# A change to a kernel

A Trainium2 kernel in Tile. Each change is traced through the code before it is run; then its result is given, and at the end why.

## The inputs

From the reference program:

~~~python
kernel_name = 'mk_rec_standalone_d1_rec_9f20fc'
def setup_inputs(seed: int = 0):
    np.random.seed(seed)
    _w = jnp.asarray
    def _rec_inputs():
        import jax
        import jax.numpy as jnp
        _rk = jax.random.key(seed)
        r_sparse_embedding = -9.29491e-06 + 0.100016 * jax.random.normal(jax.random.fold_in(_rk, 1), (1024, 39, 64), jnp.float32)
        return r_sparse_embedding
    r_sparse_embedding = _rec_inputs()
    def _L0_rec_setup():
        import jax, jax.numpy as jnp
        import numpy as np
        B, F, E = (2048, 39, 64)
        HID = [64, 64, 64]
        def _cin_layer(Xk, X0, W, b):
            O = W.shape[0]
            Hk, Fdim = (Xk.shape[1], X0.shape[1])
            Wr = W.reshape(O, Hk, Fdim)
            return jnp.einsum('bhe,bfe,ohf->boe', Xk, X0, Wr) + b[None, :, None]
        key = jax.random.key(seed)
        ks = jax.random.split(key, 10)
        x = jax.random.normal(ks[0], (B, F, E), dtype=jnp.float32) * 0.1
        in0, in12 = (F * F, F * HID[0])
        W0 = jax.random.normal(ks[1], (HID[0], in0), dtype=jnp.float32) * 0.02
        b0 = jnp.zeros((HID[0],), dtype=jnp.float32)
        W1 = jax.random.normal(ks[2], (HID[1], in12), dtype=jnp.float32) * 0.02
        b1 = jnp.zeros((HID[1],), dtype=jnp.float32)
        W2 = jax.random.normal(ks[3], (HID[2], in12), dtype=jnp.float32) * 0.02
        b2 = jnp.zeros((HID[2],), dtype=jnp.float32)
        fc_w = jax.random.normal(ks[4], (1, sum(HID)), dtype=jnp.float32) * 0.05
        fc_b = jnp.zeros((1,), dtype=jnp.float32)
        return {'sparse_embedding': x, 'W0': W0, 'b0': b0, 'W1': W1, 'b1': b1, 'W2': W2, 'b2': b2, 'fc_w': fc_w, 'fc_b': fc_b}
    _L0_rec_all = _L0_rec_setup()
    _L0_rec_in = {k: v for k, v in _L0_rec_all.items() if k in ('W0', 'b0', 'W1', 'b1', 'W2', 'b2', 'fc_w', 'fc_b', )}
    del _L0_rec_all
    return {
        "r_sparse_embedding": r_sparse_embedding,
        "L0_rec_W0": _L0_rec_in["W0"],
        "L0_rec_b0": _L0_rec_in["b0"],
        "L0_rec_W1": _L0_rec_in["W1"],
        "L0_rec_b1": _L0_rec_in["b1"],
        "L0_rec_W2": _L0_rec_in["W2"],
        "L0_rec_b2": _L0_rec_in["b2"],
        "L0_rec_fc_w": _L0_rec_in["fc_w"],
        "L0_rec_fc_b": _L0_rec_in["fc_b"],
    }
~~~

## The kernel

This version passes the check below.

~~~python
from contextlib import ExitStack
import concourse.bass as bass
import concourse.tile as tile
from concourse import mybir
from concourse._compat import with_exitstack
F32 = mybir.dt.float32
I32 = mybir.dt.int32
AF = mybir.ActivationFunctionType
ALU = mybir.AluOpType
AX = mybir.AxisListType
B, F, E, H = 1024, 39, 64, 64
FH = F * H
FT = F + 1
NG = 3
K = NG * F
NX = 128 - K
NT = 5
STEP = (0, 2, 2, 3, 1)
BASE = (0, 35, 11, 1, 17)
OFFSET = (0, 1, 3, 2, -1)
ONLY = 9
PAIRS = ((0, 1), (0, 2), (3, 1), (3, 2), (0, 4), (3, 4))
NPAIR = len(PAIRS)
SQUARE = 32
NCHUNK = NPAIR + 2
MM = 512
SUB = 1024
BLK = 2048
NA = 10
NQ = NA // 2
NW = 20
BB = BLK // E
SB = SUB // E
NBLK = B // BB
NTAB = 3
U_STEPS = ((10, -29), (20, -8), (23, -2), (25, -36), (28, 32))
V_STEPS = ((0, -3), (20, 6), (25, 33), (28, -35), (31, -39))
def label(i, row):
    if row < K:
        return (row % F + BASE[i] + STEP[i] * (row // F)) % F
    e = row - K
    if i == NT - 1 and e < ONLY:
        return F
    return 3 * e + (e >= ONLY) + (e > ONLY) + OFFSET[i]
def small_labels(r):
    u = 4 + r + 2 * min(r, 23) + sum(by for at, by in U_STEPS if r >= at)
    return u, u + sum(by for at, by in V_STEPS if r >= at)
def split(labels, taken):
    rows = []
    for row, ab in enumerate(labels):
        key = tuple(sorted(ab))
        if key not in taken:
            taken.add(key)
            rows.append((row, *ab))
    runs = []
    while rows:
        n = 1
        if len(rows) > 1:
            by = [y - x for x, y in zip(rows[0], rows[1])]
            kind = (rows[0][1] == rows[0][2], rows[0][2] == F)
            while (
                n < len(rows)
                and by[0] == 1
                and by[1] > 0
                and by[2] == (0 if kind[1] else by[1])
                and [y - x for x, y in zip(rows[n - 1], rows[n])] == by
                and (rows[n][1] == rows[n][2], rows[n][2] == F) == kind
            ):
                n += 1
        row, p, q = rows[0]
        runs.append((row, n, p, q, by[1] if n > 1 else 1, by[2] if n > 1 else 1))
        rows = rows[n:]
    return runs
_taken = set()
RUNS = [
    split([(label(i, row), label(k, row)) for row in range(128)], _taken) for i, k in PAIRS
]
RUNS.append(split([small_labels(r) for r in range(SQUARE)], _taken))
RUNS.append(split([(small_labels(r)[0], F) for r in range(SQUARE)], _taken))
assert _taken == {(a, b) for a in range(F) for b in range(a, FT)}
assert max(2 * s + b for s, b in zip(STEP, BASE)) <= F
@with_exitstack
def cin_kernel(ctx: ExitStack, tc: tile.TileContext, x, w0t, b0, w1, b1, w2, b2, fc_w, fc_b, out):
    nc = tc.nc
    PSUM = bass.MemoryType.PSUM
    DRAM = bass.MemoryType.DRAM
    const = ctx.enter_context(tc.tile_pool(name="const", bufs=1))
    dram = ctx.enter_context(tc.tile_pool(name="dram", bufs=1, space=DRAM))
    prods = ctx.enter_context(tc.tile_pool(name="prods", bufs=4))
    psum = ctx.enter_context(tc.tile_pool(name="psum", bufs=8, space=PSUM))
    ctx.enter_context(tc.manual_schedule())
    xv = x.rearrange("b f e -> f b e")
    xd = [dram.tile([2 * FT, BLK], F32, name=f"xd{k}") for k in range(NTAB)]
    xh = [dram.tile([F, SUB], F32, name=f"xh{k}") for k in range(2)]
    def bank(name):
        return psum.tile([128, MM], F32, name=name, tag="po")
    def load(n, engine=nc.sync):
        first = n % 2 * FT
        engine.dma_start(
            xd[n // 2 % NTAB][first : first + F].rearrange("f (b e) -> f b e", e=E),
            xv[:, n * BB : (n + 1) * BB, :],
        )
    def gather_rows(dst, table, k):
        nc.gpsimd.indirect_dma_start(
            dst, None, table, bass.IndirectOffsetOnAxis(ap=lists[:, k : k + 1], axis=0)
        )
    def roll(n, tiles=range(NT)):
        for i in tiles:
            k = n % 2 * NT + i
            gather_rows(rt[n % 2][:, i], xd[n // 2 % NTAB][: FT if k < NT else 2 * FT], k)
    def roll_small(n):
        table = xd[n // 2 % NTAB].rearrange("f (t c) -> (f t) c", c=SUB)
        for k, dst in enumerate((ut, vt)):
            gather_rows(dst[n // 2 % 2], table, 2 * NT + k)
    wa = const.tile([128, NCHUNK, 3 * H], F32, name="wa")
    columns = const.tile([128, 7], F32, name="columns")
    v2 = const.tile([128, 2, H], F32, name="v2")
    fc0s, b0s = columns[:, 1:2], columns[:, 3:4]
    fcb = const.tile([1, 1], F32, name="fcb")
    wfin = const.tile([H + F, 1], F32, name="wfin")
    kfin = const.tile([1, 1], F32, name="kfin")
    lists = const.tile([128, 2 * NT + 2], I32, name="lists")
    rt = [const.tile([128, NT, BLK], F32, name=f"r{k}") for k in range(2)]
    ut = [const.tile([128, SUB], F32, name=f"u{k}") for k in range(2)]
    vt = [const.tile([128, SUB], F32, name=f"v{k}") for k in range(2)]
    ones = const.tile([16, 2, 128], F32, name="ones")
    ones1 = const.tile([16, 2, 128], F32, name="ones1")
    both = const.tile([128, F * FT], F32, name="both")
    pairs = const.tile([128, NCHUNK, 128], F32, name="pairs")
    unit = const.tile([128, 128], F32, name="unit")
    def product(n, c, cols=slice(0, BLK), p=None):
        if p is None:
            p = prods.tile([128, BLK], F32, name="p", tag="p")
        if c < NPAIR:
            i, k = PAIRS[c]
            r = rt[n % 2]
            nc.vector.tensor_tensor(p[:, cols], r[:, i, cols], r[:, k, cols], ALU.mult)
        else:
            nc.vector.tensor_tensor(p[:, 0:SUB], ut[n // 2 % 2], vt[n // 2 % 2], ALU.mult)
        return p
    prep = tc.tile_pool(name="prep", bufs=1)
    with prep as prep:
        w2s = prep.tile([128, FH // 2], F32, name="w2s")
        w1s = prep.tile([128, FH // 2], F32, name="w1s")
        w0s = prep.tile([128, NW * H], F32, name="w0s")
        part = prep.tile([FT, 4 * NA, H], F32, name="part")
        fcrow = prep.tile([1, 3 * H], F32, name="fcrow")
        brow = prep.tile([1, 3 * H], F32, name="brow")
        fcrow2 = prep.tile([1, H, 2], F32, name="fcrow2")
        fc2 = prep.tile([128, H], F32, name="fc2")
        warm = prep.tile([1, 1], F32, name="warm")
        place = prep.tile([128, 1], I32, name="place")
        apart = prep.tile([128, 128], I32, name="apart")
        shifts = prep.tile([128, 3, NT], F32, name="shifts")
        steps_at = prep.tile([128, 2, 5], F32, name="steps_at")
        steps_by = prep.tile([128, 2, 5], F32, name="steps_by")
        lane = prep.tile([128, 1], I32, name="lane")
        parity = prep.tile([128, 2], I32, name="parity")
        mask = prep.tile([128, 2], F32, name="mask")
        nc.vector.memset(ones, 1.0)
        nc.vector.memset(fc2, 0.0)
        nc.vector.memset(v2, 0.0)
        nc.vector.memset(warm, 0.0)
        w0v = w0t.rearrange("b a h -> b (a h)")
        nc.sync.dma_start(fcrow, fc_w)
        for k, t in enumerate((b0, b1, b2)):
            nc.sync.dma_start(brow[:, k * H : k * H + H], t.rearrange("(o h) -> o h", o=1))
        nc.scalar.dma_start(w2s, w2.rearrange("o (s n) -> (o s) n", s=2))
        def load_half(k):
            nc.scalar.dma_start(
                xh[k].rearrange("f (b e) -> b f e", e=E), x[k * SB : (k + 1) * SB]
            )
        load_half(0)
        for s, n in enumerate((NW, F - NW)):
            nc.scalar.dma_start(
                w0s[H * s : H * s + F, 0 : n * H], w0v[:, s * NW * H : (s * NW + n) * H]
            )
        for s in range(2):
            nc.scalar.dma_start(
                w1s[H * s : H * s + H], w1[:, s * FH // 2 : (s + 1) * FH // 2]
            )
        load_half(1)
        nc.gpsimd.iota(place, pattern=[[0, 1]], base=0, channel_multiplier=1)
        nc.gpsimd.iota(apart, pattern=[[1, 128]], base=0, channel_multiplier=-1)
        nc.scalar.copy(warm, warm)
        pv = [bank("pv") for _ in range(2)]
        pt = [bank("pt") for _ in range(2)] + pv
        idle = bank("idle")
        pw = [bank("pw") for _ in range(2)]
        small = bank("small")
        def spin(n=1, cols=MM // 2):
            for _ in range(n):
                nc.tensor.matmul(
                    idle[:, 0:cols],
                    nc.const_aps.tensor(1.0, (128, 128), F32),
                    nc.const_aps.tensor(1.0, (128, cols), F32),
                    start=True,
                    stop=True,
                )
        spin(1, MM)
        tmp = prep.tile([128, 16], F32, name="tmp")
        wide = prep.tile([128, 5, NT], F32, name="wide")
        fields_of = prep.tile([128, NT], F32, name="fields_of")
        used = [0]
        def new():
            used[0] += 1
            return tmp[:, used[0] - 1 : used[0]]
        def step(x, at, by, out=None):
            out = new() if out is None else out
            nc.vector.tensor_scalar(out, x, at, by, ALU.is_ge, ALU.mult)
            return out
        def fused(out, x, scalar, y, op0, op1):
            nc.vector.scalar_tensor_tensor(out, x, scalar, y, op0, op1)
        row, j, f0, late, v, extra = (new() for _ in range(6))
        nc.vector.tensor_scalar(parity[:, 1:2], place, 1, None, ALU.bitwise_and)
        nc.gpsimd.tensor_copy(mask[:, 1:2], parity[:, 1:2])
        nc.gpsimd.tensor_scalar(mask[:, 0:1], mask[:, 1:2], -1.0, 1.0, ALU.mult, ALU.add)
        for i in range(NT):
            at = OFFSET[i] - 3 * K + (0 if i < NT - 1 else -F)
            for k, by in enumerate((STEP[i], BASE[i], at)):
                nc.gpsimd.memset(shifts[:, k, i : i + 1], float(by))
        for s in range(2):
            nc.gpsimd.tensor_copy(fcrow2[:, :, s], fcrow[:, 2 * H : 3 * H])
        one = ones[0:1, 0, 0:1]
        def turn_row(h, at, row, k):
            dst = small[h : h + H, at : at + 1]
            nc.tensor.matmul(dst, row[:, k * H : k * H + H], one, start=True, stop=True)
        nc.tensor.matmul(
            small[:, 0:1], fcrow2.rearrange("p h s -> p (h s)"), one, start=True, stop=True
        )
        for k, at in enumerate((1, 2, 4)):
            turn_row(0, at, fcrow, k)
        for k in range(2):
            turn_row(H, k + 1, fcrow, k)
        spin(1, MM)
        nc.vector.tensor_copy(row, place)
        step(row, F, 1.0, j)
        step(row, K + ONLY, 1.0, late)
        fused(j, row, 2.0 * F, j, ALU.is_ge, ALU.add)
        fused(v, row, float(K + ONLY + 1), late, ALU.is_ge, ALU.add)
        step(row, K, 1.0, extra)
        fused(f0, j, -float(F), row, ALU.mult, ALU.add)
        fused(v, row, 3.0, v, ALU.mult, ALU.add)
        nc.vector.tensor_scalar(wide[:, 0], shifts[:, 1], f0, None, ALU.add)
        nc.vector.tensor_scalar(wide[:, 3], shifts[:, 2], v, None, ALU.add)
        fused(wide[:, 1], shifts[:, 0], j, wide[:, 0], ALU.mult, ALU.add)
        nc.vector.tensor_scalar(
            wide[:, 3, NT - 1 : NT], wide[:, 3, NT - 1 : NT], late, float(F), ALU.mult, ALU.add
        )
        step(wide[:, 1], F, -float(F), wide[:, 2])
        nc.vector.tensor_tensor(wide[:, 1], wide[:, 1], wide[:, 2], ALU.add)
        nc.vector.tensor_tensor(wide[:, 4], wide[:, 3], wide[:, 1], ALU.subtract)
        fused(fields_of, wide[:, 4], extra, wide[:, 1], ALU.mult, ALU.add)
        nc.vector.tensor_copy(lists[:, 0:NT], fields_of)
        nc.vector.tensor_scalar(lists[:, NT : 2 * NT], fields_of, float(FT), None, ALU.add)
        for k, series in enumerate((U_STEPS, V_STEPS)):
            for i, (at, by) in enumerate(series):
                nc.gpsimd.memset(steps_at[:, k, i : i + 1], float(at))
                nc.gpsimd.memset(steps_by[:, k, i : i + 1], float(by))
        nc.gpsimd.memset(pairs, 0.0)
        bothv = both.rearrange("p (a b) -> p a b", b=FT)
        nc.gpsimd.memset(bothv[0:H, :, F], 0.0)
        def fill_ones(k, engine, src):
            engine.dma_start(xd[k][F::FT].rearrange("r (p c) -> p r c", c=128), src)
        fill_ones(0, nc.gpsimd, ones)
        nc.vector.tensor_scalar(fc2[:, 0::32], mask, small[:, 0:1], None, ALU.mult)
        nc.vector.tensor_scalar(unit, apart, 0, None, ALU.is_equal)
        r, most, seat, far = (new() for _ in range(4))
        both_of = prep.tile([128, 2], F32, name="both_of")
        jumps = prep.tile([128, 2], F32, name="jumps")
        nc.vector.tensor_scalar(lane, place, SQUARE - 1, None, ALU.bitwise_and)
        nc.vector.tensor_copy(r, lane)
        step(row, 32.0, 1.0, seat)
        nc.vector.tensor_scalar(steps_at, steps_at, r, None, ALU.is_le)
        nc.vector.tensor_scalar(most, r, 23.0, 2.0, ALU.min, ALU.mult)
        nc.vector.tensor_tensor(steps_at, steps_at, steps_by, ALU.mult)
        fused(seat, row, 96.0, seat, ALU.is_ge, ALU.add)
        step(row, 64.0, 2.0 * FT - 1.0, far)
        nc.vector.tensor_reduce(jumps, steps_at, AX.X, ALU.add)
        fused(most, r, 4.0, most, ALU.add, ALU.add)
        nc.vector.tensor_tensor(seat, seat, far, ALU.add)
        nc.vector.tensor_tensor(both_of[:, 0:1], most, jumps[:, 0:1], ALU.add)
        nc.vector.tensor_tensor(both_of[:, 1:2], both_of[:, 0:1], jumps[:, 1:2], ALU.add)
        nc.vector.tensor_scalar(lists[:, 2 * NT :], both_of, 2.0, seat, ALU.mult, ALU.add)
        halves = [slice(0, SUB), slice(SUB, BLK)]
        for k, cols in enumerate(halves):
            for i in range(4):
                gather_rows(rt[0][:, i, cols], xh[k], i)
            if not k:
                load(1, nc.gpsimd)
        for k, cols in enumerate(halves):
            nc.sync.dma_start(xd[0][0:F, cols], xh[k])
        roll(0, (4,))
        blocks = prep.tile([128, 2, 320], F32, name="blocks")
        w2v = w2s.rearrange("p (h f) -> p h f", f=F)
        for k in range(2):
            for u in range(2):
                f0 = u * 19 + k * 10
                nc.tensor.matmul(
                    pv[k][H * u : H * u + H, 0:320],
                    fc2,
                    w2v[:, :, f0 : f0 + 10],
                    start=True,
                    stop=True,
                )
        for s in range(2):
            for k in range(NW // 2):
                n = min(128, (F - NW * s) * H - k * 128)
                nc.tensor.transpose(
                    pw[s][0:n, k * FT : k * FT + F],
                    w0s[H * s : H * s + F, k * 128 : k * 128 + n],
                    unit[H * s : H * s + F, H * s : H * s + F],
                )
        spin(1, MM)
        for h in (0, H):
            turn_row(h, 3, brow, 0)
        for k in (1, 2):
            turn_row(0, k + 4, brow, k)
        spin()
        for k in range(2):
            nc.vector.transpose(
                blocks[:, k].rearrange("p (f h) -> p f h", h=32),
                pv[k][:, 0:320].rearrange("p (h f) -> p f h", f=10),
            )
        column = blocks.rearrange("h k (f j) -> h (k f) j", j=32)[:, :, 0]
        for s in range(2):
            rows = slice(H * s, H * s + H)
            nc.scalar.copy(v2[rows, s, F:FT], small[rows, 2:3])
        for s in range(2):
            rows = slice(H * s, H * s + H)
            nc.vector.tensor_copy(v2[rows, s, 0:20], column[0:H])
            nc.scalar.copy(v2[rows, s, 20:F], column[H:128, 1:20])
        roll_small(0)
        roll(1)
        nc.sync.dma_start(fcb, fc_b.rearrange("(p o) -> p o", o=1))
        fill_ones(2, nc.gpsimd, ones)
        copies = (nc.vector.tensor_copy, nc.scalar.copy)
        for k, (a, n) in enumerate(((0, NW), (NW, F - NW))):
            for t in range(2):
                m = (n + 1 - t) // 2
                src = pw[k][H * t : H * t + H, 0 : m * FT].rearrange("h (a b) -> h a b", b=FT)
                copies[k](bothv[0:H, a + t : a + t + 2 * m - 1 : 2, 0:F], src[:, :, 0:F])
        w1v = w1s.rearrange("o (h f) -> o h f", f=F)
        groups = [(k, min(NA * k, F - NA)) for k in range(4)]
        for k, a in groups:
            nc.tensor.matmul(
                pt[k][:, 0 : 32 * NA],
                v2.rearrange("o s b -> o (s b)"),
                w1v[:, :, a : a + NA],
                start=True,
                stop=True,
            )
        for k, a in groups:
            slots = part[:, NA * k : NA * k + NA].rearrange("b (j t) h -> b t j h", t=2)
            for s in range(2):
                copies[k % 2](
                    slots[:, :, :, 32 * s : 32 * s + 32],
                    pt[k][H * s : H * s + FT, 0 : 32 * NA].rearrange(
                        "b (h t j) -> b t j h", t=2, h=32
                    ),
                )
        turns = pw + pt[0:2]
        for k, a in groups:
            for j in range(NQ):
                nc.tensor.transpose(
                    turns[k][:, j * FT : j * FT + FT],
                    part[:, NA * k + 2 * j : NA * k + 2 * j + 2].rearrange("b a h -> b (a h)"),
                    unit[0:FT, 0:FT],
                )
        for k, a in groups:
            for t in range(2):
                lo = max(NA * k, a + NQ * t)
                n = a + NQ * t + NQ - lo
                copies[k % 2](
                    both[H:128, lo * FT : (lo + n) * FT],
                    turns[k][H * t : H * t + H, (NQ - n) * FT : NQ * FT],
                )
        spin(2, MM)
        first = [prods.tile([128, BLK], F32, name="p", tag="p") for _ in range(3)]
    def weight_rows(c):
        for at, n, a, b, sa, sb in RUNS[c]:
            out = pairs[:, c, at : at + n]
            def diagonal(p, q, sp, sq):
                at, by = p * FT + q, sp * FT + sq
                return both[:, at : at + by * (n - 1) + 1 : by]
            if b == F or a == b:
                nc.scalar.copy(out, diagonal(a, b, sa, sb))
            else:
                nc.vector.tensor_tensor(
                    out, diagonal(a, b, sa, sb), diagonal(b, a, sb, sa), ALU.add
                )
    def spread(c):
        for n in (SQUARE, 2 * SQUARE):
            nc.scalar.copy(pairs[:, c, n : 2 * n], pairs[:, c, 0:n])
    turned = []
    def weight_turn(c):
        place = len(turned) % 4 * 128
        if not place:
            tr = bank("tr")
        else:
            tr = turned[-1]
        turned.append(tr)
        nc.tensor.transpose(tr[:, place : place + 128], pairs[:, c], unit)
        nc.scalar.copy(wa[:, c, 0 : 2 * H], tr[:, place : place + 2 * H])
        nc.scalar.copy(wa[:, c, 2 * H :], tr[:, place : place + H])
    work = ctx.enter_context(tc.tile_pool(name="work", bufs=2))
    sums = const.tile([H + F, B], F32, name="sums")
    po, g = {}, {}
    def open_block(n):
        if n not in po:
            po[n] = [bank("po") for _ in range(BLK // MM)]
    def multiply(n, c, p, quarters=range(BLK // MM)):
        open_block(n)
        for m in quarters:
            side = m % 2 * H
            nc.tensor.matmul(
                po[n][m],
                wa[:, c, side : side + 2 * H],
                p[:, bass.ts(m, MM)],
                start=n % 2 == 0 and c == 0,
                stop=n % 2 == 1 and c == NPAIR - 1,
            )
    def join(n, p):
        open_block(n + 1)
        def tiles(t, side):
            rows = slice(SQUARE * t, SQUARE * t + SQUARE)
            return rows, po[n + t // 2][2 * t % 4 + side]
        for side in range(2):
            for t in range(4):
                for half in range(2):
                    rows, dst = tiles(t, side)
                    at = (side + half) * H
                    nc.tensor.matmul(
                        dst[half * H : half * H + H],
                        wa[rows, NPAIR, at : at + H],
                        p[rows, bass.ts(side, MM)],
                        start=t >= 2,
                        stop=t < 2 and half == side,
                    )
        for t in range(4):
            for side in range(2):
                rows, dst = tiles(t, side)
                half = (1 - side) * H
                nc.tensor.matmul(
                    dst[half : half + H],
                    wa[rows, NPAIR + 1, H : 2 * H],
                    ut[n // 2 % 2][rows, bass.ts(side, MM)],
                    start=False,
                    stop=t < 2,
                )
    def fields(n):
        g[n] = []
        for m in range(BLK // SUB):
            gt = work.tile([H + F, SUB], F32, name="g", tag="g")
            nc.scalar.copy(gt[H : H + F], rt[n % 2][0:F, 0, bass.ts(m, SUB)])
            g[n].append(gt)
    def finish_bank(n, m, z):
        one, other = slice(m % 2 * H, m % 2 * H + H), slice((m + 1) % 2 * H, (m + 1) % 2 * H + H)
        nc.scalar.activation(z[one], po[n][m][other], AF.Identity, bias=fc0s[other])
        at = bass.ts(m % 2, MM)
        return lambda: nc.vector.scalar_tensor_tensor(
            g[n][m // 2][0:H, at], po[n][m][one], b0s[one], z[one], ALU.add, ALU.mult
        )
    def finish(n):
        z = [work.tile([128, MM], F32, name="z", tag="z") for _ in range(BLK // SUB)]
        then = [finish_bank(n, m, z[m // 2]) for m in range(BLK // MM)]
        for m in range(BLK // MM):
            then[m]()
            if m % 2:
                b_at = n * BB + m // 2 * SB
                nc.vector.tensor_reduce(
                    sums[:, b_at : b_at + SB],
                    g[n][m // 2].rearrange("p (b e) -> p b e", e=E),
                    AX.X,
                    ALU.add,
                )
    def finish_quarter(n, m):
        z = work.tile([128, MM], F32, name="z", tag="z")
        finish_bank(n, m, z)()
        b_at = n * BB + m * MM // E
        nc.vector.tensor_reduce(
            sums[:, b_at : b_at + MM // E],
            g[n][m // 2][:, bass.ts(m % 2, MM)].rearrange("p (b e) -> p b e", e=E),
            AX.X,
            ALU.add,
        )
    def last_weights(pk):
        fc1, fc2, b1c, b2c = (columns[0:H, at : at + 1] for at in (2, 4, 5, 6))
        nc.tensor.matmul(pk[0:F, 0:1], v2[0:H, 0, 0:F], b1c, start=True, stop=True)
        nc.tensor.matmul(pk[0:1, 1:2], b1c, fc1, start=True, stop=False)
        nc.tensor.matmul(pk[0:1, 1:2], b2c, fc2, start=False, stop=True)
        nc.vector.memset(wfin[0:H], 1.0)
        nc.scalar.copy(wfin[H : H + F], pk[0:F, 0:1])
        nc.scalar.activation(kfin, pk[0:1, 1:2], AF.Identity, bias=fcb, scale=float(E))
    AHEAD = 4
    TAIL = 2
    steps = []
    for n in range(0, NBLK, 2):
        steps += [(n, c) for c in range(NPAIR + 1)] + [(n + 1, c) for c in range(NPAIR)]
    over = {at: n for at, (n, c) in enumerate(steps) if c == NPAIR - n % 2}
    p = {}
    for k, (n, c) in enumerate(steps[:3]):
        p[n, c] = first[k]
        if k != 1:
            weight_rows(c)
        if not k:
            weight_turn(c)
            spin()
            spin(1, MM // 4)
        if k < 2:
            for m in range(2):
                product(n, c, slice(m * MM, (m + 1) * MM), p[n, c])
                if not k and not m:
                    weight_rows(steps[1][1])
        else:
            product(n, c, halves[0], p[n, c])
    nc.scalar.copy(columns[0:H, 1:7], small[0:H, 1:7])
    nc.scalar.copy(columns[H:128, 1:4], small[H:128, 1:4])
    for n, c in steps[:3]:
        product(n, c, halves[1], p[n, c])
    n, c = steps[3]
    weight_rows(c)
    p[n, c] = product(n, c)
    for k, (n, c) in enumerate(steps[:3]):
        multiply(n, c, p[n, c], (0,))
        if k < 2:
            weight_turn(steps[k + 1][1])
        multiply(n, c, p[n, c], (1,))
    for at, (n, c) in enumerate(steps[:-TAIL]):
        if c == 0 and 2 <= n and n + 4 < NBLK:
            load(n + 4)
        quarters = range(BLK // MM)
        if at < 3:
            quarters = quarters[2:]
        if at < NPAIR and at > 1:
            multiply(n, c, p[n, c], quarters[:1])
            weight_turn(steps[at + 1][1])
            if at == NPAIR - 1:
                weight_turn(NPAIR + 1)
            quarters = quarters[1:]
        if c == NPAIR:
            join(n, p.pop((n, c)))
        else:
            multiply(n, c, p.pop((n, c)), quarters)
        if not at:
            fields(0)
            nc.scalar.copy(ones1, ones)
            fill_ones(1, nc.sync, ones1)
            for k in (2, 3):
                load(k)
        if at == NPAIR - 2:
            weight_rows(NPAIR + 1)
            for k in (NPAIR, NPAIR + 1):
                spread(k)
        if at == NPAIR + 3:
            last_weights(bank("pk"))
        if at - 1 in over:
            finish(over[at - 1])
            fields(over[at - 1] + 1)
        if at + AHEAD < len(steps):
            n, c = steps[at + AHEAD]
            if at + AHEAD <= NPAIR:
                weight_rows(c)
            p[n, c] = product(n, c)
            if c == NPAIR - 1 and n + 2 < NBLK:
                roll(n + 2)
                if n % 2 == 0:
                    roll_small(n + 2)
                if n < 2:
                    load(n + 4, nc.gpsimd)
    for m in range(BLK // MM):
        for n, c in steps[-TAIL:]:
            multiply(n, c, p[n, c], (m,))
        finish_quarter(NBLK - 1, m)
    y = const.tile([1, B], F32, name="y")
    outv = out.rearrange("b o -> o b")
    done = B - MM // E
    for lo, hi in ((0, MM), (MM, done), (done, B)):
        py = bank("py")[0:1, 0 : hi - lo]
        nc.tensor.matmul(py, wfin, sums[:, lo:hi], start=True, stop=True)
        if hi < B:
            nc.scalar.activation(y[:, lo:hi], py, AF.Identity, bias=kfin)
        else:
            nc.vector.tensor_scalar(y[:, lo:hi], py, kfin, None, ALU.add)
    nc.scalar.dma_start(outv[:, 0:done], y[:, 0:done])
    nc.sync.dma_start(outv[:, done:B], y[:, done:B])
def kernel(
    r_sparse_embedding,
    L0_rec_W0,
    L0_rec_b0,
    L0_rec_W1,
    L0_rec_b1,
    L0_rec_W2,
    L0_rec_b2,
    L0_rec_fc_w,
    L0_rec_fc_b,
):
    import numpy as np
    import concourse.bacc as bacc
    from concourse.bass_utils import run_bass_kernel_spmd
    ins = {
        "x": r_sparse_embedding,
        "w0t": np.asarray(L0_rec_W0).reshape(H, F, F).transpose(2, 1, 0),
        "b0": L0_rec_b0,
        "w1": L0_rec_W1,
        "b1": L0_rec_b1,
        "w2": L0_rec_W2,
        "b2": L0_rec_b2,
        "fc_w": L0_rec_fc_w,
        "fc_b": L0_rec_fc_b,
    }
    nc = bacc.Bacc("TRN2", target_bir_lowering=False, num_devices=1)
    arrays, args = {}, []
    for name, a in ins.items():
        a = np.ascontiguousarray(a)
        arrays[f"in_{name}"] = a
        args.append(
            nc.dram_tensor(f"in_{name}", a.shape, mybir.dt.from_np(a.dtype), kind="ExternalInput").ap()
        )
    args.append(nc.dram_tensor("out_y", (B, 1), F32, kind="ExternalOutput").ap())
    with tile.TileContext(nc) as tc:
        cin_kernel(tc, *args)
    r = run_bass_kernel_spmd(nc, [arrays], core_ids=[0])
    return r.results[0]["out_y"]
~~~

## The check

Each version is built for the chip and then run in the instruction-level simulator with its race detector on. The run must end, and the outputs must be finite and agree with the reference within bounds. A version can fail by a data race, a semaphore race, a deadlock, NaN or inf, wrong values, a read of memory that it has not written, or a refusal by the build. The simulator fills memory that was never written with NaN and refuses most reads of bytes that still belong to an earlier tile. Tile gives a tile its slot at its first write; tiles of one tag take their slots in the order in which the code first writes them, while other ready work may be reordered; a deadlock over slots is found when the kernel is built.

## Change 1, to the kernel above

~~~diff
--- before.py
+++ after.py
@@ -28,7 +28,8 @@
 BLK = 2048
 NA = 10
 NQ = NA // 2
-NW = 20
+NW = 3
+NF = F // NW
 BB = BLK // E
 SB = SUB // E
 NBLK = B // BB
@@ -113,9 +114,9 @@
         for k, dst in enumerate((ut, vt)):
             gather_rows(dst[n // 2 % 2], table, 2 * NT + k)
     wa = const.tile([128, NCHUNK, 3 * H], F32, name="wa")
-    columns = const.tile([128, 7], F32, name="columns")
+    columns = const.tile([128, 6], F32, name="columns")
     v2 = const.tile([128, 2, H], F32, name="v2")
-    fc0s, b0s = columns[:, 1:2], columns[:, 3:4]
+    fc0s, b0s = columns[:, 1:2], columns[:, 2:3]
     fcb = const.tile([1, 1], F32, name="fcb")
     wfin = const.tile([H + F, 1], F32, name="wfin")
     kfin = const.tile([1, 1], F32, name="kfin")
@@ -142,11 +143,13 @@
     with prep as prep:
         w2s = prep.tile([128, FH // 2], F32, name="w2s")
         w1s = prep.tile([128, FH // 2], F32, name="w1s")
-        w0s = prep.tile([128, NW * H], F32, name="w0s")
+        w0s = prep.tile([NW * F, NF * H], F32, name="w0s")
         part = prep.tile([FT, 4 * NA, H], F32, name="part")
         fcrow = prep.tile([1, 3 * H], F32, name="fcrow")
         brow = prep.tile([1, 3 * H], F32, name="brow")
-        fcrow2 = prep.tile([1, H, 2], F32, name="fcrow2")
+        fcrow2 = prep.tile([1, 2, H, 2], F32, name="fcrow2")
+        brow2 = prep.tile([1, 1, H, 2], F32, name="brow2")
+        twice = prep.tile([128, H, 2], F32, name="twice")
         fc2 = prep.tile([128, H], F32, name="fc2")
         warm = prep.tile([1, 1], F32, name="warm")
         place = prep.tile([128, 1], I32, name="place")
@@ -161,28 +164,25 @@
         nc.vector.memset(fc2, 0.0)
         nc.vector.memset(v2, 0.0)
         nc.vector.memset(warm, 0.0)
-        w0v = w0t.rearrange("b a h -> b (a h)")
         nc.sync.dma_start(fcrow, fc_w)
         for k, t in enumerate((b0, b1, b2)):
             nc.sync.dma_start(brow[:, k * H : k * H + H], t.rearrange("(o h) -> o h", o=1))
-        nc.scalar.dma_start(w2s, w2.rearrange("o (s n) -> (o s) n", s=2))
         def load_half(k):
             nc.scalar.dma_start(
                 xh[k].rearrange("f (b e) -> b f e", e=E), x[k * SB : (k + 1) * SB]
             )
         load_half(0)
-        for s, n in enumerate((NW, F - NW)):
-            nc.scalar.dma_start(
-                w0s[H * s : H * s + F, 0 : n * H], w0v[:, s * NW * H : (s * NW + n) * H]
-            )
-        for s in range(2):
-            nc.scalar.dma_start(
-                w1s[H * s : H * s + H], w1[:, s * FH // 2 : (s + 1) * FH // 2]
-            )
+        nc.scalar.dma_start(w2s, w2.rearrange("o (s n) -> (o s) n", s=2))
+        nc.scalar.dma_start(w0s, w0t.rearrange("b (s a) h -> (b s) (a h)", s=NW))
+        nc.scalar.dma_start(w1s, w1.rearrange("o (s n) -> (o s) n", s=2))
         load_half(1)
         nc.gpsimd.iota(place, pattern=[[0, 1]], base=0, channel_multiplier=1)
         nc.gpsimd.iota(apart, pattern=[[1, 128]], base=0, channel_multiplier=-1)
         nc.scalar.copy(warm, warm)
+        nc.scalar.copy(
+            pairs.rearrange("p c n -> p (c n)"),
+            nc.const_aps.tensor(0.0, (128, NCHUNK * 128), F32),
+        )
         pv = [bank("pv") for _ in range(2)]
         pt = [bank("pt") for _ in range(2)] + pv
         idle = bank("idle")
@@ -197,7 +197,7 @@
                     start=True,
                     stop=True,
                 )
-        spin(1, MM)
+        spin(2, MM)
         tmp = prep.tile([128, 16], F32, name="tmp")
         wide = prep.tile([128, 5, NT], F32, name="wide")
         fields_of = prep.tile([128, NT], F32, name="fields_of")
@@ -219,20 +219,29 @@
             at = OFFSET[i] - 3 * K + (0 if i < NT - 1 else -F)
             for k, by in enumerate((STEP[i], BASE[i], at)):
                 nc.gpsimd.memset(shifts[:, k, i : i + 1], float(by))
-        for s in range(2):
-            nc.gpsimd.tensor_copy(fcrow2[:, :, s], fcrow[:, 2 * H : 3 * H])
+        for k, series in enumerate((U_STEPS, V_STEPS)):
+            for i, (at, by) in enumerate(series):
+                nc.gpsimd.memset(steps_at[:, k, i : i + 1], float(at))
+                nc.gpsimd.memset(steps_by[:, k, i : i + 1], float(by))
+        bothv = both.rearrange("p (a b) -> p a b", b=FT)
+        nc.gpsimd.memset(bothv[0:H, :, F], 0.0)
         one = ones[0:1, 0, 0:1]
+        def double(dst, src):
+            for s in range(2):
+                nc.gpsimd.tensor_copy(dst[:, :, :, s].rearrange("p k h -> p (k h)"), src)
+        def turn(dst, row):
+            nc.tensor.matmul(dst, row, one, start=True, stop=True)
         def turn_row(h, at, row, k):
-            dst = small[h : h + H, at : at + 1]
-            nc.tensor.matmul(dst, row[:, k * H : k * H + H], one, start=True, stop=True)
-        nc.tensor.matmul(
-            small[:, 0:1], fcrow2.rearrange("p h s -> p (h s)"), one, start=True, stop=True
-        )
-        for k, at in enumerate((1, 2, 4)):
-            turn_row(0, at, fcrow, k)
-        for k in range(2):
-            turn_row(H, k + 1, fcrow, k)
-        spin(1, MM)
+            turn(small[h : h + H, at : at + 1], row[:, k * H : k * H + H])
+        def turn_twice(at, row, k):
+            turn(small[:, at : at + 1], row[:, k].rearrange("p h s -> p (h s)"))
+        double(fcrow2, fcrow[:, H : 3 * H])
+        turn_twice(0, fcrow2, 1)
+        turn_twice(6, fcrow2, 0)
+        for h in (0, H):
+            turn_row(h, 1, fcrow, 0)
+        turn_row(0, 4, fcrow, 2)
+        spin(1, MM // 2)
         nc.vector.tensor_copy(row, place)
         step(row, F, 1.0, j)
         step(row, K + ONLY, 1.0, late)
@@ -253,18 +262,17 @@
         fused(fields_of, wide[:, 4], extra, wide[:, 1], ALU.mult, ALU.add)
         nc.vector.tensor_copy(lists[:, 0:NT], fields_of)
         nc.vector.tensor_scalar(lists[:, NT : 2 * NT], fields_of, float(FT), None, ALU.add)
-        for k, series in enumerate((U_STEPS, V_STEPS)):
-            for i, (at, by) in enumerate(series):
-                nc.gpsimd.memset(steps_at[:, k, i : i + 1], float(at))
-                nc.gpsimd.memset(steps_by[:, k, i : i + 1], float(by))
-        nc.gpsimd.memset(pairs, 0.0)
-        bothv = both.rearrange("p (a b) -> p a b", b=FT)
-        nc.gpsimd.memset(bothv[0:H, :, F], 0.0)
         def fill_ones(k, engine, src):
             engine.dma_start(xd[k][F::FT].rearrange("r (p c) -> p r c", c=128), src)
         fill_ones(0, nc.gpsimd, ones)
+        nc.vector.tensor_scalar(unit, apart, 0, None, ALU.is_equal)
+        for h in (0, H):
+            rows = slice(h, h + H)
+            nc.vector.tensor_copy(
+                twice[rows], unit[rows, rows].unsqueeze(2).to_broadcast([H, H, 2])
+            )
         nc.vector.tensor_scalar(fc2[:, 0::32], mask, small[:, 0:1], None, ALU.mult)
-        nc.vector.tensor_scalar(unit, apart, 0, None, ALU.is_equal)
+        nc.vector.tensor_scalar(v2[:, :, F], mask, small[:, 6:7], None, ALU.mult)
         r, most, seat, far = (new() for _ in range(4))
         both_of = prep.tile([128, 2], F32, name="both_of")
         jumps = prep.tile([128, 2], F32, name="jumps")
@@ -276,20 +284,22 @@
         nc.vector.tensor_tensor(steps_at, steps_at, steps_by, ALU.mult)
         fused(seat, row, 96.0, seat, ALU.is_ge, ALU.add)
         step(row, 64.0, 2.0 * FT - 1.0, far)
-        nc.vector.tensor_reduce(jumps, steps_at, AX.X, ALU.add)
-        fused(most, r, 4.0, most, ALU.add, ALU.add)
-        nc.vector.tensor_tensor(seat, seat, far, ALU.add)
-        nc.vector.tensor_tensor(both_of[:, 0:1], most, jumps[:, 0:1], ALU.add)
-        nc.vector.tensor_tensor(both_of[:, 1:2], both_of[:, 0:1], jumps[:, 1:2], ALU.add)
-        nc.vector.tensor_scalar(lists[:, 2 * NT :], both_of, 2.0, seat, ALU.mult, ALU.add)
+        def rest_of_small_lists():
+            nc.vector.tensor_reduce(jumps, steps_at, AX.X, ALU.add)
+            fused(most, r, 4.0, most, ALU.add, ALU.add)
+            nc.vector.tensor_tensor(seat, seat, far, ALU.add)
+            nc.vector.tensor_tensor(both_of[:, 0:1], most, jumps[:, 0:1], ALU.add)
+            nc.vector.tensor_tensor(both_of[:, 1:2], both_of[:, 0:1], jumps[:, 1:2], ALU.add)
+            nc.vector.tensor_scalar(lists[:, 2 * NT :], both_of, 2.0, seat, ALU.mult, ALU.add)
         halves = [slice(0, SUB), slice(SUB, BLK)]
         for k, cols in enumerate(halves):
             for i in range(4):
                 gather_rows(rt[0][:, i, cols], xh[k], i)
             if not k:
                 load(1, nc.gpsimd)
-        for k, cols in enumerate(halves):
-            nc.sync.dma_start(xd[0][0:F, cols], xh[k])
+                double(brow2, brow[:, H : 2 * H])
+        for k in (1, 0):
+            nc.sync.dma_start(xd[0][0:F, halves[k]], xh[k])
         roll(0, (4,))
         blocks = prep.tile([128, 2, 320], F32, name="blocks")
         w2v = w2s.rearrange("p (h f) -> p h f", f=F)
@@ -303,43 +313,57 @@
                     start=True,
                     stop=True,
                 )
-        for s in range(2):
-            for k in range(NW // 2):
-                n = min(128, (F - NW * s) * H - k * 128)
-                nc.tensor.transpose(
-                    pw[s][0:n, k * FT : k * FT + F],
-                    w0s[H * s : H * s + F, k * 128 : k * 128 + n],
-                    unit[H * s : H * s + F, H * s : H * s + F],
-                )
-        spin(1, MM)
-        for h in (0, H):
-            turn_row(h, 3, brow, 0)
-        for k in (1, 2):
-            turn_row(0, k + 4, brow, k)
         spin()
+        def turn_w0(k):
+            n = min(128, NF * H - k * 128)
+            nc.tensor.transpose(
+                pw[k // 4][0:n, k % 4 * NW * F : (k % 4 + 1) * NW * F],
+                w0s[:, k * 128 : k * 128 + n],
+                unit[0 : NW * F, 0 : NW * F],
+            )
+        for k in range(4):
+            turn_w0(k)
         for k in range(2):
             nc.vector.transpose(
                 blocks[:, k].rearrange("p (f h) -> p f h", h=32),
                 pv[k][:, 0:320].rearrange("p (h f) -> p f h", f=10),
             )
         column = blocks.rearrange("h k (f j) -> h (k f) j", j=32)[:, :, 0]
-        for s in range(2):
-            rows = slice(H * s, H * s + H)
-            nc.scalar.copy(v2[rows, s, F:FT], small[rows, 2:3])
-        for s in range(2):
-            rows = slice(H * s, H * s + H)
-            nc.vector.tensor_copy(v2[rows, s, 0:20], column[0:H])
-            nc.scalar.copy(v2[rows, s, 20:F], column[H:128, 1:20])
+        for u, (lo, n) in enumerate(((0, 20), (1, 19))):
+            rows = slice(H * u, H * u + H)
+            nc.tensor.matmul(
+                pv[u][:, 0:n],
+                twice[rows].rearrange("p h s -> p (h s)"),
+                column[rows, lo : lo + n],
+                start=True,
+                stop=True,
+            )
+        for k in range(4, 7):
+            turn_w0(k)
+        spin()
+        for u, (lo, n) in enumerate(((0, 20), (20, 19))):
+            nc.vector.tensor_tensor(
+                v2[:, :, lo : lo + n],
+                pv[u][:, 0:n].unsqueeze(1).to_broadcast([128, 2, n]),
+                mask.unsqueeze(2).to_broadcast([128, 2, n]),
+                ALU.mult,
+            )
+        copies = (nc.vector.tensor_copy, nc.scalar.copy)
+        both3 = both.rearrange("p (s a b) -> p a b s", s=NW, b=FT)
+        for k, n in enumerate((8, 5)):
+            for t in range(2):
+                m = (n + 1 - t) // 2
+                copies[1 - k](
+                    both3[0:H, 8 * k + t : 8 * k + t + 2 * m - 1 : 2, 0:F],
+                    pw[k][H * t : H * t + H, 0 : m * NW * F].rearrange(
+                        "h (a b s) -> h a b s", b=F, s=NW
+                    ),
+                )
+        rest_of_small_lists()
         roll_small(0)
         roll(1)
         nc.sync.dma_start(fcb, fc_b.rearrange("(p o) -> p o", o=1))
         fill_ones(2, nc.gpsimd, ones)
-        copies = (nc.vector.tensor_copy, nc.scalar.copy)
-        for k, (a, n) in enumerate(((0, NW), (NW, F - NW))):
-            for t in range(2):
-                m = (n + 1 - t) // 2
-                src = pw[k][H * t : H * t + H, 0 : m * FT].rearrange("h (a b) -> h a b", b=FT)
-                copies[k](bothv[0:H, a + t : a + t + 2 * m - 1 : 2, 0:F], src[:, :, 0:F])
         w1v = w1s.rearrange("o (h f) -> o h f", f=F)
         groups = [(k, min(NA * k, F - NA)) for k in range(4)]
         for k, a in groups:
@@ -375,7 +399,12 @@
                     both[H:128, lo * FT : (lo + n) * FT],
                     turns[k][H * t : H * t + H, (NQ - n) * FT : NQ * FT],
                 )
-        spin(2, MM)
+        spin(1, MM)
+        for h in (0, H):
+            turn_row(h, 2, brow, 0)
+        turn_twice(3, brow2, 0)
+        turn_row(0, 5, brow, 2)
+        spin(1, MM)
         first = [prods.tile([128, BLK], F32, name="p", tag="p") for _ in range(3)]
     def weight_rows(c):
         for at, n, a, b, sa, sb in RUNS[c]:
@@ -485,9 +514,10 @@
             ALU.add,
         )
     def last_weights(pk):
-        fc1, fc2, b1c, b2c = (columns[0:H, at : at + 1] for at in (2, 4, 5, 6))
-        nc.tensor.matmul(pk[0:F, 0:1], v2[0:H, 0, 0:F], b1c, start=True, stop=True)
-        nc.tensor.matmul(pk[0:1, 1:2], b1c, fc1, start=True, stop=False)
+        b1c = columns[:, 3:4]
+        fc2, b2c = columns[0:H, 4:5], columns[0:H, 5:6]
+        nc.tensor.matmul(pk[0:F, 0:1], v2[:, 0, 0:F], b1c, start=True, stop=True)
+        nc.tensor.matmul(pk[0:1, 1:2], b1c, v2[:, 0, F:FT], start=True, stop=False)
         nc.tensor.matmul(pk[0:1, 1:2], b2c, fc2, start=False, stop=True)
         nc.vector.memset(wfin[0:H], 1.0)
         nc.scalar.copy(wfin[H : H + F], pk[0:F, 0:1])
@@ -514,7 +544,7 @@
                     weight_rows(steps[1][1])
         else:
             product(n, c, halves[0], p[n, c])
-    nc.scalar.copy(columns[0:H, 1:7], small[0:H, 1:7])
+    nc.scalar.copy(columns[0:H, 1:6], small[0:H, 1:6])
     nc.scalar.copy(columns[H:128, 1:4], small[H:128, 1:4])
     for n, c in steps[:3]:
         product(n, c, halves[1], p[n, c])
~~~

### Trace

1. The hunks, in order.
 - `NW` goes from 20 to 3 and `NF` = 13 is new.
 - `columns` shrinks to 6 columns, and `b0s` moves to column 2.
 - `w0s` becomes [117, 832], `fcrow2` becomes [1,2,64,2], and `brow2` and `twice` are new.
 - The scalar queue's loads are reordered. `w2s` moves behind `load_half(0)`. `w0s` loads in one DMA. `w1s` takes partition order (o s).
 - `pairs` is zeroed by ScalarE instead of GpSimd, and the spin counts change.
 - The memsets of `steps_at`, `steps_by` and `bothv` move earlier.
 - `small` gets a new column assignment through `turn_row` and `turn_twice`.
 - `twice` is built from `unit`, and `v2[:, :, F]` comes from `mask` times `small[:,6]`.
 - The tail of the small-list arithmetic moves into `rest_of_small_lists`.
 - `xd[0]` is filled half 1 first.
 - Seven `turn_w0` transposes go to `pw`. Two matmuls go to `pv[u]`. `v2` is written by broadcast products. The `both` copies are rewritten and moved earlier.
 - The bias turns move to the end of prep.
 - `last_weights` and the `columns` copy use the new columns.

2. w0 load. `"b (s a) h -> (b s) (a h)"` with s=3 gives partition 3b+s and free a'·64+h, where a = 13s+a'. The source strides are b 2496 = 3·832 and s 832, so both groups merge. The shape [117, 832] equals `[NW*F, NF*H]`. 117 partitions fit in 128.

3. `turn_w0(k)`. For k=0, n=128 and columns 0:117 of `pw[0]`. For k=3, columns 351:468. For k=6, n = min(128, 832−768) = 64, `pw[1]` columns 234:351. The last column is 468 of 512, so each output stays in one bank. Output row t·64+h holds a' = 2k+t, and output column 3b+s. The identity is `unit[0:117, 0:117]`, written whole by VectorE earlier. `w0s` is written in full by its DMA.

4. Do the copies put it where the old code did? `both3` views `both` as s·520 + a'·40 + b = (13s+a')·40 + b, the old a·40+b. First block, n=8: t=0 gives m=4, slice 0:7:2, so a' = 0,2,4,6; t=1 gives 1:8:2. Second block, n=5: t=0 gives m=3, slice 8:13:2, so 8,10,12; t=1 gives m=2, slice 9:12:2, so 9,11. `pw[1]` rows 64:128 are read only for columns 0:234, written by k=4 and 5, so the half-height k=6 is not read there. Both sides are [64, m, 39, 3]. Column b=39 of rows 0:64 comes from the `bothv[0:H, :, F]` memset. All of `both` is covered.

5. `fcrow2`. `dst[:, :, :, s]` has strides k 128 and h 2; 64·2 = 128, so it merges to 128 elements, matching `fcrow[:, H : 3 * H]`. Index 1 is the third fc part, index 0 the second. `turn_twice(0, fcrow2, 1)` puts fc part 2 doubled in column 0, as before. Column 6 gets part 1 doubled over partitions 2h+s. `brow2` holds b1 in the same form, from `brow[:, H:2H]`, after that row's DMA.

6. `v2`. `w1s` is now at partition 2o+s, so v2 must be nonzero at [2o+s, s]. `twice[rows]` is an identity with each column doubled, so `pv[u][2h+t, f]` = `column[64u+h, lo+f]`. The column rows 64u..64u+63 hold h = 0..63 of f = 19u + index. u=0 with lo=0, n=20 gives f 0..19; u=1 with lo=1, n=19 gives 20..38, matching destinations 0 and 20. `mask[:,0]` is 1 on even partitions and `mask[:,1]` on odd ones, so the product leaves exactly s = parity. Field F takes fc part 1 with the same mask. Columns 40..63 keep the memset zero. The contraction with `w1v` therefore yields row 64s+b, which `pt[k][H * s : H * s + FT` reads.

7. Is `pv` overwritten too soon? The new matmuls read `column`, hence both `nc.vector.transpose` results, which read `pv[0]` and `pv[1]`. The write follows those reads by data as well as by the tile's tracked hazard. The later `pt[2]`, `pt[3]` matmuls reuse those banks but read `v2`, which the DVE products produce from `pv`.

8. Could row tiles collide? u=0 uses partitions 0:64 into `pv[0]`, u=1 uses 64:128 into `pv[1]`. PE neighbours `turn_w0(3)` and `turn_w0(4)` write `pw[0]` and `pw[1]`. The Trainium skill's page on PSUM names two row tiles into one bank × quadrant as the danger; no neighbouring pair shares a bank here. Both operands of each matmul start at the same partition, 0 or 64.

9. VectorE operands. The product takes one PSUM tensor (`pv`) and one SBUF tensor (`mask`), both of shape [128,2,n]. The skill's PSUM page allows one tensor input from PSUM, and a pointer scalar such as `small[:, 6:7]` does not count. `twice[64:128]` reads `unit[64:128, 64:128]`, a single input. GpSimd gets SBUF operands only.

10. `small` columns before the copies: 1 is fc0 in both halves, 2 is b0 in both halves, 3 is b1 doubled over 128, 4 is fc2 in the lower half, 5 is b2 in the lower half. `columns[0:H, 1:6]` and `columns[H:128, 1:4]` read exactly written bytes. All turns use `start=True` with one matmul each, so cleared bits lose no data. `fc0s` = column 1 and `b0s` = column 2 agree.

11. `last_weights`. v2[:,0] is nonzero on even partitions 2h, where `columns[:,3]` holds b1[h]; the 128-row sum equals the old 64-row one. The second term, b1·fc1, reads `v2[:, 0, F:FT]` likewise. Output sizes stay [39,1] and [1,1].

12. The operands that `rest_of_small_lists` closes over are `r, most, seat, far, jumps, both_of, steps_at, lists`. Between definition and call the loops rebind k, cols, i, u, f0, s, n, h, rows, lo. None is used inside. It runs before `roll_small(0)`, the first reader of list columns 10 and 11. Gathers before it read columns 0..4.

13. `pairs` zeroing: `const_aps.tensor(0.0, (128, 1024), F32)` against "p c n" = 8·128 = 1024. It precedes `weight_rows` in program order. Whether the 0.0 constant is registered is not printed; the 1.0 one is used in the same form.

14. PSUM slots. First writes still run idle, small, pv, pw, pt, eight tiles; `small` was already read after prep, and `tr` comes later as before. Prep space: −1792 for `w0s`, +512 each for `fcrow2`, `brow2`, `twice`, net −256 bytes. The `xd[0]` halves are disjoint columns, so their order is free and the gather waits for both.

15. Weighing: nothing traced fails. The riskiest new access is the matmul overwriting `pv[u]` while its transpose source lies there, closed by its need for `column`, which both transposes produce. What remains is a builder refusal of a broadcast view or the constant. The forecast is a pass.

Verdict before the run: it passes the check (chance of passing: 90 in 100).

### Result

The version passed the check.

## Why change 1 passed

A near version read memory that it had not written, or went out of bounds:

~~~text
RuntimeError: Attempt to read data for sbuf tensor lists_79 (id: 12) accessed memory that's uninitialized
~~~

From that version to this one:

~~~diff
--- before.py
+++ after.py
@@ -349,9 +349,4 @@
                 ALU.mult,
             )
-        roll(0, (4,))
-        roll_small(0)
-        roll(1)
-        nc.sync.dma_start(fcb, fc_b.rearrange("(p o) -> p o", o=1))
-        fill_ones(2, nc.gpsimd, ones)
         copies = (nc.vector.tensor_copy, nc.scalar.copy)
         both3 = both.rearrange("p (s a b) -> p a b s", s=NW, b=FT)
@@ -366,4 +361,8 @@
                 )
         rest_of_small_lists()
+        roll_small(0)
+        roll(1)
+        nc.sync.dma_start(fcb, fc_b.rearrange("(p o) -> p o", o=1))
+        fill_ones(2, nc.gpsimd, ones)
         w1v = w1s.rearrange("o (h f) -> o h f", f=F)
         groups = [(k, min(NA * k, F - NA)) for k in range(4)]
~~~

The place most easily broken is the split of the small-list arithmetic. The change moves the write of columns 10 and 11, `lists[:, 2 * NT :]`, into `rest_of_small_lists()`, so nothing writes them until that call. `roll_small(0)` reads them through `lists[:, k : k + 1]` with k = 10 and 11. In this version the call comes directly before `roll_small(0)`. Dependencies follow the order in which the code issues accesses, so the gathers wait for the write.

The near version issues `roll_small(0)` right after the `v2` products, ahead of `rest_of_small_lists()`. A read traced before its writer gets no wait for it. The later write could only be ordered behind the read. The message names `lists_79` as uninitialized, and columns 10 and 11 are the only ones without a writer at that point. The other readers moved with it are safe: `roll(1)` reads columns 5 to 9, and the near version's extra `roll(0, (4,))` reads column 4. Both ranges are written before the function is even defined. The message names no instruction, so the first gather of `roll_small(0)` is the likely reader.

The deciding rule, that a read must be issued after its writer, comes from the code order and the message.

On a chip. No chip run of this version is shown, and a pass in the simulator leaves that open.

The trace in hindsight. The forecast was right. Step 12 decided it: it puts `rest_of_small_lists()` before `roll_small(0)`, "the first reader of list columns 10 and 11", which is the order the near version reversed.

One detail of step 12 is false: "rebind k, cols, i, u, f0, s, n, h, rows, lo". Between the definition and the call no loop at that level rebinds `s` or `h`, while `t` and `m` are rebound and were left out. None of them is used in the function, so the conclusion stands.

Step 15 ranked the `pv[u]` overwrite as riskiest; the near run points at `lists` instead. The result settles the doubts left in steps 13 and 15: the 0.0 constant and the broadcast views build.

To carry over. When a computation is wrapped in a function and called later, find the first issued reader of every slice that it writes, column by column, and check that the call comes before that reader.
